# Warming the exponential table on ScalarE during the first image-token norm, with a one-column scratch tile

A Trainium2 kernel in raw Bass, reviewed for correctness before it was run.

## The reference

~~~python
import numpy as np
import jax
import jax.numpy as jnp
def _softmax(x, axis=-1):
    return jax.nn.softmax(x, axis=axis)
def _gelu(x):
    return jax.nn.gelu(x, approximate=True)
def _silu(x):
    return jax.nn.silu(x)
def _sigmoid(x):
    return jax.nn.sigmoid(x)
def _layernorm(x, axis=-1, eps=1e-05):
    m = jnp.mean(x, axis=axis, keepdims=True)
    v = jnp.var(x, axis=axis, keepdims=True)
    return (x - m) / jnp.sqrt(v + eps)
def _scatter_add(tgt, idx, src, axis=0):
    return tgt.at[idx].add(src)
def _segment_sum(src, seg, n):
    return jax.ops.segment_sum(src, seg, n)
kernel_name = 'mk_xattn_seq_d2_seqx_r4_21ef65'
def setup_inputs(seed: int=0):
    np.random.seed(seed)
    _w = jnp.asarray
    def _rec_inputs():
        import jax
        import jax.numpy as jnp
        _rk = jax.random.key(seed)
        x = -0.000719 + 1.001 * jax.random.normal(jax.random.fold_in(_rk, 1), (4, 512, 320), jnp.float32)
        _lenS = 512 - jax.random.randint(jax.random.fold_in(_rk, 7), (4,), 0, max(1, 512 // 4) + 1, jnp.int32)
        _lenS2 = 1024 - jax.random.randint(jax.random.fold_in(_rk, 8), (4,), 0, max(1, 1024 // 4) + 1, jnp.int32)
        _ctx_2048P = jax.random.normal(jax.random.fold_in(_rk, 11), (4, 16, 512), jnp.float32)
        _ctx_2048c = jax.random.dirichlet(jax.random.fold_in(_rk, 511), 0.3 * jnp.ones((16,), jnp.float32), (4, 1024))
        _ctx_2048t = jnp.einsum('bsk,bkd->bsd', _ctx_2048c, _ctx_2048P)
        _ctx_2048t = _ctx_2048t * jax.lax.rsqrt(jnp.mean(jnp.square(_ctx_2048t)) + 1e-12) * 0.953939
        ctx_2048 = 0.00257118 + 0.99863 * (_ctx_2048t + 0.3 * jax.random.normal(jax.random.fold_in(_rk, 611), (4, 1024, 512), jnp.float32))
        fside_S_0 = jax.random.uniform(jax.random.fold_in(_rk, 12), (512,), jnp.float32, 0.0, 0.999706)
        return (x, ctx_2048, fside_S_0)
    x, ctx_2048, fside_S_0 = _rec_inputs()
    def _L0_xattn_setup():
        import jax, jax.numpy as jnp
        import numpy as np
        HEADS = 20
        NUM_TOKENS = 4
        IP_SCALE = 1.0
        SEM_SCALE = 0.5
        RESCALE = 1.0
        EPS = 1e-12
        def _l2norm(x, axis=-1):
            n = jnp.sqrt(jnp.sum(x * x, axis=axis, keepdims=True))
            return x / jnp.maximum(n, EPS)
        key = jax.random.key(seed)
        ks = jax.random.split(key, 10)
        B, S, C = (2, 256, 320)
        T, E = (81, 512)
        inp = {'hidden_states': jax.random.normal(ks[0], (B, S, C), jnp.float32), 'encoder_hidden_states': jax.random.normal(ks[1], (B, T, E), jnp.float32), 'spatial_mask': jax.random.uniform(ks[2], (S,), jnp.float32), 'W_q': jax.random.normal(ks[3], (C, C), jnp.float32) * C ** (-0.5), 'W_k': jax.random.normal(ks[4], (E, C), jnp.float32) * E ** (-0.5), 'W_v': jax.random.normal(ks[5], (E, C), jnp.float32) * E ** (-0.5), 'W_k_ip': jax.random.normal(ks[6], (E, C), jnp.float32) * E ** (-0.5), 'W_v_ip': jax.random.normal(ks[7], (E, C), jnp.float32) * E ** (-0.5), 'W_out': jax.random.normal(ks[8], (C, C), jnp.float32) * C ** (-0.5), 'b_out': jnp.zeros((C,), jnp.float32)}
        return inp
    _L0_xattn_all = _L0_xattn_setup()
    _L0_xattn_in = {k: v for k, v in _L0_xattn_all.items() if k in ('W_q', 'W_k', 'W_v', 'W_k_ip', 'W_v_ip', 'W_out', 'b_out')}
    del _L0_xattn_all
    def _L1_xattn_setup():
        import jax, jax.numpy as jnp
        import numpy as np
        NUM_HEADS = 20
        TEXT_LEN = 77
        IP_SCALE = 1.0
        def _attend(q, k, v, sm_scale):
            scores = jnp.einsum('bhsd,bhld->bhsl', q, k) * sm_scale
            probs = jax.nn.softmax(scores, axis=-1)
            return jnp.einsum('bhsl,bhld->bhsd', probs, v)
        def _split_heads(x, h):
            b, s, c = x.shape
            return x.reshape(b, s, h, c // h).transpose(0, 2, 1, 3)
        def _merge_heads(x):
            b, h, s, d = x.shape
            return x.transpose(0, 2, 1, 3).reshape(b, s, h * d)
        key = jax.random.key(seed)
        ks = jax.random.split(key, 8)
        B, S, C, CC, L = (8, 1024, 320, 512, TEXT_LEN + 4)
        sd_q = 1.0 / np.sqrt(C)
        sd_kv = 1.0 / np.sqrt(CC)
        return {'hidden_states': jax.random.normal(ks[0], (B, S, C), jnp.float32), 'encoder_hidden_states': jax.random.normal(ks[1], (B, L, CC), jnp.float32), 'Wq': jax.random.normal(ks[2], (C, C), jnp.float32) * sd_q, 'Wk': jax.random.normal(ks[3], (C, CC), jnp.float32) * sd_kv, 'Wv': jax.random.normal(ks[4], (C, CC), jnp.float32) * sd_kv, 'Wk_ip': jax.random.normal(ks[5], (C, CC), jnp.float32) * sd_kv, 'Wv_ip': jax.random.normal(ks[6], (C, CC), jnp.float32) * sd_kv, 'Wo': jax.random.normal(ks[7], (C, C), jnp.float32) * sd_q, 'bo': jnp.zeros((C,), jnp.float32)}
    _L1_xattn_all = _L1_xattn_setup()
    _L1_xattn_in = {k: v for k, v in _L1_xattn_all.items() if k in ('Wq', 'Wk', 'Wv', 'Wk_ip', 'Wv_ip', 'Wo', 'bo')}
    del _L1_xattn_all
    return {'x': x, 'ctx_2048': ctx_2048, 'fside_S_0': fside_S_0, 'L0_xattn_W_q': _L0_xattn_in['W_q'], 'L0_xattn_W_k': _L0_xattn_in['W_k'], 'L0_xattn_W_v': _L0_xattn_in['W_v'], 'L0_xattn_W_k_ip': _L0_xattn_in['W_k_ip'], 'L0_xattn_W_v_ip': _L0_xattn_in['W_v_ip'], 'L0_xattn_W_out': _L0_xattn_in['W_out'], 'L0_xattn_b_out': _L0_xattn_in['b_out'], 'L1_xattn_Wq': _L1_xattn_in['Wq'], 'L1_xattn_Wk': _L1_xattn_in['Wk'], 'L1_xattn_Wv': _L1_xattn_in['Wv'], 'L1_xattn_Wk_ip': _L1_xattn_in['Wk_ip'], 'L1_xattn_Wv_ip': _L1_xattn_in['Wv_ip'], 'L1_xattn_Wo': _L1_xattn_in['Wo'], 'L1_xattn_bo': _L1_xattn_in['bo']}
def reference(x, ctx_2048, fside_S_0, L0_xattn_W_q, L0_xattn_W_k, L0_xattn_W_v, L0_xattn_W_k_ip, L0_xattn_W_v_ip, L0_xattn_W_out, L0_xattn_b_out, L1_xattn_Wq, L1_xattn_Wk, L1_xattn_Wv, L1_xattn_Wk_ip, L1_xattn_Wv_ip, L1_xattn_Wo, L1_xattn_bo):
    import jax
    import jax.numpy as jnp
    def _L0_xattn_ref(hidden_states, encoder_hidden_states, spatial_mask, W_q, W_k, W_v, W_k_ip, W_v_ip, W_out, b_out):
        import jax, jax.numpy as jnp
        import numpy as np
        HEADS = 20
        NUM_TOKENS = 4
        IP_SCALE = 1.0
        SEM_SCALE = 0.5
        RESCALE = 1.0
        EPS = 1e-12
        def _l2norm(x, axis=-1):
            n = jnp.sqrt(jnp.sum(x * x, axis=axis, keepdims=True))
            return x / jnp.maximum(n, EPS)
        B, S, C = hidden_states.shape
        H = HEADS
        Dh = C // H
        attn_scale = Dh ** (-0.5)
        residual = hidden_states
        text_ehs = encoder_hidden_states[:, :-NUM_TOKENS]
        ip_ehs = encoder_hidden_states[:, -NUM_TOKENS:]
        def heads(x):
            return x.reshape(B, -1, H, Dh).transpose(0, 2, 1, 3)
        q = heads(hidden_states @ W_q)
        k_t = heads(text_ehs @ W_k)
        v_t = heads(text_ehs @ W_v)
        scores_t = jnp.einsum('bhsd,bhtd->bhst', q, k_t) * attn_scale
        probs_t = jax.nn.softmax(scores_t, axis=-1)
        text_out = jnp.einsum('bhst,bhtd->bhsd', probs_t, v_t)
        text_out = text_out.transpose(0, 2, 1, 3).reshape(B, S, C)
        k_ip = heads(ip_ehs @ W_k_ip)
        v_ip = heads(ip_ehs @ W_v_ip)
        attn_scores = jnp.einsum('bhsd,bhnd->bhsn', q, k_ip) * attn_scale
        qsem = jnp.einsum('bhst,bte->bhse', probs_t, text_ehs)
        qsem = _l2norm(qsem)
        ip_n = _l2norm(ip_ehs)
        sem = jnp.einsum('bhse,bne->bhsn', qsem, ip_n)
        sem = jax.lax.stop_gradient(sem)
        fused = attn_scores + SEM_SCALE * sem
        probs_ip = jax.nn.softmax(fused, axis=-1)
        probs_ip = probs_ip * spatial_mask[None, None, :, None]
        ip_out = jnp.einsum('bhsn,bhnd->bhsd', probs_ip, v_ip)
        ip_out = ip_out.transpose(0, 2, 1, 3).reshape(B, S, C)
        out = text_out + IP_SCALE * ip_out
        out = out @ W_out + b_out
        out = out + residual
        return out / RESCALE
    def _L1_xattn_ref(hidden_states, encoder_hidden_states, Wq, Wk, Wv, Wk_ip, Wv_ip, Wo, bo):
        import jax, jax.numpy as jnp
        import numpy as np
        NUM_HEADS = 20
        TEXT_LEN = 77
        IP_SCALE = 1.0
        def _attend(q, k, v, sm_scale):
            scores = jnp.einsum('bhsd,bhld->bhsl', q, k) * sm_scale
            probs = jax.nn.softmax(scores, axis=-1)
            return jnp.einsum('bhsl,bhld->bhsd', probs, v)
        def _split_heads(x, h):
            b, s, c = x.shape
            return x.reshape(b, s, h, c // h).transpose(0, 2, 1, 3)
        def _merge_heads(x):
            b, h, s, d = x.shape
            return x.transpose(0, 2, 1, 3).reshape(b, s, h * d)
        residual = hidden_states
        B, S, C = hidden_states.shape
        H = NUM_HEADS
        D = C // H
        sm_scale = 1.0 / jnp.sqrt(jnp.asarray(D, hidden_states.dtype))
        text = encoder_hidden_states[:, :TEXT_LEN, :]
        ip = encoder_hidden_states[:, TEXT_LEN:, :]
        q = _split_heads(hidden_states @ Wq.T, H)
        k = _split_heads(text @ Wk.T, H)
        v = _split_heads(text @ Wv.T, H)
        out_text = _merge_heads(_attend(q, k, v, sm_scale))
        k_ip = _split_heads(ip @ Wk_ip.T, H)
        v_ip = _split_heads(ip @ Wv_ip.T, H)
        out_ip = _merge_heads(_attend(q, k_ip, v_ip, sm_scale))
        out = out_text + IP_SCALE * out_ip
        out = out @ Wo.T + bo
        return out + residual
    x = _L0_xattn_ref(x, ctx_2048, fside_S_0, L0_xattn_W_q, L0_xattn_W_k, L0_xattn_W_v, L0_xattn_W_k_ip, L0_xattn_W_v_ip, L0_xattn_W_out, L0_xattn_b_out)
    x = _L1_xattn_ref(x, ctx_2048, L1_xattn_Wq, L1_xattn_Wk, L1_xattn_Wv, L1_xattn_Wk_ip, L1_xattn_Wv_ip, L1_xattn_Wo, L1_xattn_bo)
    return x
_drawn_inputs = setup_inputs
def setup_inputs(seed=0):
    import zlib
    import numpy as np
    out = dict(_drawn_inputs(seed))
    spreads = {'L0_xattn_b_out': (0.0, 0.1), 'L1_xattn_bo': (0.0, 0.1)}
    factors = {}
    for name, (base, spread) in spreads.items():
        noise = np.random.default_rng([zlib.crc32(name.encode()), seed]).standard_normal(out[name].shape)
        drawn = base * np.exp(spread * noise) if base else spread * noise
        out[name] = jnp.asarray(drawn.astype(out[name].dtype))
    for name, factor in factors.items():
        out[name] = (out[name] * factor).astype(out[name].dtype)
    return out
~~~

## The kernel before

This version passed the check below.

Parts that the change does not touch are left out, as marked.

~~~python
import math
from collections import Counter, deque
from contextlib import ExitStack
import concourse.bass as bass
from concourse import mybir
ALU = mybir.AluOpType
ACT = mybir.ActivationFunctionType
F32 = mybir.dt.float32
F32R = mybir.dt.float32r
BF16 = mybir.dt.bfloat16
AX_X = mybir.AxisListType.X
P = 128
HEADS = 20
GROUP = 2
RING = 5
EPS = 1e-12
LOWEST = -3.0e38
SEM_SCALE = 0.5
LAG_UNITS = 124
WINDOW = 4
PRODUCTS = 6
IP, TEXT1 = 4, 77
KEY_EDGE = (IP, TEXT1)
Q_RUNS = ((0, 3, 0), (3, 5, 1), (5, 6, 2))
K_RUNS = ((0, 3), (3, 5), (5, 6))
VH = 22
VCOLS = 2 * VH
SEG = 256
V_SLOTS = 2
V1 = 33
CTX_COL = 17
SUM_COL = (16, 32)
P_SLOTS = 4
E_SLOTS = 3
SPACING = 2
BACKLOG = 5
MAX_SPAN = {"lead": (8, 4), "woven": (12, 9), "tail": (8, 14)}
ROWS_BEHIND = {"lead": 1, "woven": 3, "tail": 6}
BATCHES, PARTS = 4, 2
B, SQ, D, E, T = BATCHES * PARTS, 512 // PARTS, 320, 512, 1024
DH = D // HEADS
SCALE = float(DH) ** -0.5
NM = -(-D // P)
NE = E // P
NT = T // P
ST = SQ // P
HS = HEADS * ST
NG = HEADS // GROUP
MW = [min(P, D - P * m) for m in range(NM)]
UNITS = [(layer, b) for layer in range(2) for b in range(B)]
UNIT_KEYS = 2
NU = NT // UNIT_KEYS
LAST = 2 * B - 1
BLOCKS = [(P * m // DH, (P * m + MW[m]) // DH) for m in range(NM)]
PER_GROUP = GROUP * NU
LAST_LOWS = PER_GROUP
# ... lines 57 to 614 left out
                if h == 0:
                    drain()
                o.add("values", n, 0)
                values_due.append(n)
                if h == HEADS - 1:
                    urgent.append((n + 3, lambda u=u: unit_done(u)))
            if b % PARTS == PARTS - 1 and b + 1 < B and h == HEADS - 2 and c >= NU - 2:
                o.add("fetch", (b + 1) // PARTS, c - NU + 2)
            low_to(following + 1)
        else:
            if n >= tail:
                while values_due and n > tail:
                    o.add("values", values_due.popleft(), 1)
                score_to(n + 3)
                low_to(n + 2)
            o.note["head", n] = dict(o.latest_job)
            o.add("av1", n)
            hook(1 + (len(topq) + len(bgq)) // 8 if n < tail else 3)
        if n == 0:
            load_v(1)
            load_qk(2)
            load_qk(3)
        elif n == NU:
            o.add("load_bias")
        load_due(n + 1)
    rows_of(len(chunks) - 1)
    if forced:
        print("forced", forced)
    now[0] += 4
    while urgent:
        run_step()
    now[0] += 1
    run_all(*[t for job in jobs for t in job[1] if not isinstance(t, Pause)])
    last_close()
    settle()
    drain()
    return o, seq, chunks, tail
def cross_attention_pair(nc, a, out):
    o, seq, chunks, tail = plan()
    nth, job, bank_of, before, note = o.nth, o.job, o.bank, o.before, o.note
    layer_of = [UNITS[u][0] for _, u, _, _ in chunks]
    on_pool = [layer_of[n] == 1 and (n < tail or n % 8 != 4) and n < len(chunks) - LAST_LOWS for n in range(len(chunks))]
    low_nth, seen = [], [0, 0]
    for n in range(len(chunks)):
        seen[on_pool[n]] += 1
        low_nth.append(seen[on_pool[n]])
    heads0, heads1 = [0], [0]
    for n in range(len(chunks)):
        ends = chunks[n][3] == NU - 1
        heads0.append(heads0[-1] + (ends and layer_of[n] == 0))
        heads1.append(heads1[-1] + (ends and layer_of[n] == 1))
    group_nth = [sum(1 for x in range(g) if x % RING == g % RING) + 1 for g in range(len(seq))]
    qk_ready = [16 * 3 * x for x in group_nth]
    score_name = ["score0" if n < tail + 3 or (n - tail) % 2 else "acc1" for n in range(len(chunks))]
    score_before, latest_score = {}, {}
    for n, name in enumerate(score_name):
        score_before[n] = latest_score.get(name, -1)
        latest_score[name] = n
    out_name, out_before, latest_out = {}, {}, {}
    for n, (g, u, h, c) in enumerate(chunks):
        if UNITS[u][0] == 1 and c == 0:
            name = "acc0" if n >= tail and h % 2 else "av0"
            out_name[u, h], out_before[u, h] = name, latest_out.get(name)
            latest_out[name] = (u, h)
    rows_out = {}
    for s in o.steps:
        if s[0] == "l1_rows":
            rows_out[s] = len(rows_out) + 1
    ctx = ExitStack()
    with ctx:
        def sb(name, shape, dt=F32):
            return ctx.enter_context(nc.sbuf_tensor(name, shape, dt))
        def psum(name):
            return ctx.enter_context(nc.psum_tensor(name, [P, 512], F32))
        def sem(name):
            return ctx.enter_context(nc.semaphore(name))
        def scratch(name, shape, dt):
            return nc.dram_tensor(name, shape, dt, kind="Internal").ap()
        q_scr = scratch("q_scr", (2 * B, D, 6, SQ), BF16)
        k_scr = scratch("k_scr", (2 * BATCHES, D, 6, T), BF16)
        v_scr = scratch("v_scr", (2 * BATCHES, NT + 1, P, HEADS * VCOLS), F32)
        row_scr = scratch("row_scr", (6, 2, T), BF16)
        x1_scr = scratch("x1_scr", (B, D, SQ), F32)
        ident = sb("ident", [P, P])
        ones = sb("ones", [P, P])
        ones_col = sb("ones_col", [P, 1])
        ip_rows = sb("ip_rows", [P, 1])
        text_rows = sb("text_rows", [P, 1])
        head_block = sb("head_block", [HEADS * IP, D])
        mask_s = sb("mask_s", [P, PARTS * ST])
        bias = sb("bias", [P, 2, NM])
        w_o = [sb("w_o_hi", [P, NM, D], F32R), sb("w_o_lo", [P, NM, D], F32R)]
        w_q = [sb("w_q_hi", [P, NM, D], F32R), sb("w_q_lo", [P, NM, D], F32R)]
        w_q_raw, w_o_raw = sb("w_q_raw", [P, NM, D]), sb("w_o_raw", [P, NM, D])
        w_text = sb("w_text", [P, NE, D + IP])
        w_ip = sb("w_ip", [P, NE, D])
        x_raw = sb("x_raw", [P, NM, SQ])
        x_in = [sb("x_in_hi", [P, NM, SQ], F32R), sb("x_in_lo", [P, NM, SQ], F32R)]
        o_t = [sb("o_t_hi", [P, NM, SQ], F32R), sb("o_t_lo", [P, NM, SQ], F32R)]
        ctx_t = sb("ctx_t", [P, NE, T])
        tok_stage = sb("tok_stage", [P, 2, E])
        tok_v = sb("tok_v", [P, NT, 2, SEG + 2 * VCOLS], F32R)
        tok_lo = sb("tok_lo", [P, NT, E], F32R)
        q_ring = sb("q_ring", [102, RING, GROUP, SQ], BF16)
        k_ring = sb("k_ring", [102, RING, GROUP, T], BF16)
        v_ring = sb("v_ring", [P, V_SLOTS, GROUP * (NT + 1) * V1], F32R)
        prob = sb("prob", [P, E_SLOTS, 512])
        prob_hi = sb("prob_hi", [P, P_SLOTS, 512], F32R)
        prob_lo = sb("prob_lo", [P, P_SLOTS, 512], F32R)
        squares = sb("squares", [P, E], BF16)
        max_parts = sb("max_parts", [P, 2, GROUP, ST, 4])
        MR = GROUP * ST
        neg_pairs = sb("neg_pairs", [P, 2, 2, 2, MR, 2])
        row_parts = sb("row_parts", [P, 2, MR, 102], BF16)
        ident_bf = sb("ident_bf", [P, P], BF16)
        ip_scores = sb("ip_scores", [P, 2, ST, HEADS, IP])
        sum_sq = sb("sum_sq", [P, 2, ST, HEADS])
        out_rows = sb("out_rows", [P, 2, SQ])
        heads_out = [sb(f"heads_out{l}", [P, ST, HEADS, n]) for l, n in enumerate((VH, 2 * DH + 2))]
        first_v_text = heads_out[1].rearrange("p s h v -> p (s h v)")[:, 0:NE * (D + IP)].rearrange("p (c n) -> p c n", c=NE)
        ctx_ip_edge = sb("ctx_ip_edge", [P, NE, B // PARTS * IP])
        first_v_ip = prob[:].rearrange("p i s -> p (i s)")[:, 0:NE * D].rearrange("p (c n) -> p c n", c=NE)
        part_f = sb("part_f", [P, 2, 512])
        part_r = part_f
        row_const_f = [x[0:6, 0:2, :].rearrange("p i s -> p (i s)") for x in (prob, part_f)]
        part_bf = sb("part_bf", [P, 2, 3, 512], BF16)
        v_f = sb("v_f", [P, 2, D + IP])
        v_stage = sb("v_stage", [P, 2, HEADS, VCOLS], F32R)
        v_pairs = v_stage[:].rearrange("p i (x j) (k v) -> p i x (j k) v", j=2, v=VH)
        one_of = sb("one_of", [P, 4])
        val_raw = sb("val_raw", [P, 4, VCOLS])
        ip_sq = sb("ip_sq", [P, NE, IP])
        ip_n = sb("ip_n", [P, 2, IP])
        ip_rep = sb("ip_rep", [P, NE, HEADS, IP])
        v_block = sb("v_block", [HEADS * IP, 2, D])
        attn = sb("attn", [P, ST, HEADS, DH])
        w4 = sb("w4", [P, HS * IP])
        small = sb("small", [P, 6, HS])
        FUSED, TURNED = HS * IP, NM * SQ
        closing = sb("closing", [P, FUSED + SQ + TURNED])
        fused, probs_t = closing[:, 0:FUSED], closing[0:HEADS * IP, FUSED:FUSED + SQ]
        x_res = closing[:, FUSED + SQ:FUSED + SQ + TURNED].rearrange("p (m s) -> p m s", m=NM)
        acc_all = ctx.enter_context(nc.psum_tensor("acc", [P, 4, 512], F32))
        bank = {f"acc{i}": acc_all[:, i, :] for i in range(4)}
        bank.update({name: psum(name) for name in ("score0", "score1", "av0", "spare")})
        acc = [bank[f"acc{i}"] for i in range(4)]
        score = [bank[name] for name in score_name]
        s_row_f = sem("row_const_loaded")
        s_row_cast = sem("row_const_cast")
        s_row_scr = sem("row_scr_stored")
        s_const = sem("constants_loaded")
        s_mem = sem("memsets_done")
        s_x = sem("x_loaded")
        s_wq = sem("wq_loaded")
        s_wk = [sem("wk_text_loaded"), sem("wk_ip_loaded")]
        s_ctx = [sem(f"ctx_half{i}_loaded") for i in range(2)]
        s_edge = sem("edge_ctx_loaded")
        s_wv = sem("wv_loaded")
        s_wo = sem("wo_loaded")
        s_bias = sem("bias_loaded")
        s_hi = {name: sem(f"{name}_hi_done") for name in ("wq", "x", "wo")}
        s_lo = {name: sem(f"{name}_lo_done") for name in ("wq", "x", "wo")}
        s_turned = sem("o_t_hi_done")
        s_tok = [sem(f"tok_loaded{i}") for i in range(2)]
        s_qk = [sem(f"qk_ring_loaded{i}") for i in range(RING)]
        s_v0 = [sem(f"v_beside_tokens_loaded{i}") for i in range(2)]
        s_v = [sem(f"v_ring_loaded{i}") for i in range(V_SLOTS)]
        s_copied = sem("values_out_of_psum")
        s_values = sem("values_summed")
        s_part = [sem(f"part_stored{i}") for i in range(2)]
        s_vout = [sem(f"v_stored{i}") for i in range(2)]
        s_res = [sem(f"residual_loaded{i}") for i in range(NM)]
        s_xout = [sem(f"x_out_stored{i}") for i in range(NM)]
        s_score = sem("score_in_psum")
        s_main = sem("products_done")
        s_acc = sem("mix_in_psum")
        s_bg = sem("job_in_psum")
        s_exp = sem("prob_exp_done")
        s_sq = sem("squares_summed")
        s_out = sem("rows_out_of_psum")
        s_ip_root = sem("ip_norm_root")
        s_f_root = sem("fuse_root_done")
        s_f_exp = sem("fuse_exp_done")
        s_free = sem("job_out_of_psum")
        s_rows = sem("rows_out_of_psum_into_ring")
        s_low = [sem("prob_lo_dve"), sem("prob_lo_pool")]
        s_h0 = sem("split_first_done")
        s_r = sem("split_rest_done")
        s_h1 = sem("split_second_done")
        s_h2 = sem("split_third_done")
        s_v1 = sem("v_hi_done")
        s_v2 = sem("v_ones_done")
        s_v3 = sem("v_lo_done")
        s_vc = sem("v_ctx_hi_done")
        s_tokhi = sem("tok_hi_done")
        s_toklo = sem("tok_lo_done")
        s_neg = sem("neg_max_done")
        s_mx = sem("maxima_negated")
        s_parts = sem("neg_max_part_steps")
        s_comb = sem("combine_steps")
        s_fx = sem("fuse_exp_steps")
        s_fp = sem("fuse_probs_steps")
        s_ipsq = sem("ip_squares_done")
        s_ipsc = sem("ip_scale_steps")
        s_iprep = sem("ip_rep_done")
        s_first_v = sem("first_values_copied")
        x_nth = {s[1]: i for i, s in enumerate([s for s in o.steps if s[0] == "x_split"])}
        unit_nth = {s[1]: i for i, s in enumerate([s for s in o.steps if s[0] == "x_loads"])}
        wq_nth = {s[1]: i for i, s in enumerate([s for s in o.steps if s[0] == "wq_loads"])}
        wo_nth = {s[1]: i for i, s in enumerate([s for s in o.steps if s[0] == "wo_loads"])}
        turn_nth = {s[1:3]: i for i, s in enumerate([s for s in o.steps if s[0] == "turn" and s[3] == (ST if UNITS[s[1]][0] == 0 else 0)])}
        kv_unit_nth = {s[1]: i for i, s in enumerate([s for s in o.steps if s[0] == "kv_loads"])}
        split_i = {s[3]: s[4] for s in o.steps if s[0] == "split"}
        close0 = {s[1]: i for i, s in enumerate([s for s in o.steps if s[0] == "fuse_root"])}
        comb_base, comb_here, base = {}, {}, 0
        for s in o.steps:
            if s[0] in ("turn_head", "values"):
                comb_here[s] = base
            if s[0] == "combine":
                comb_base.setdefault(s[1], base)
                base += 2 if s[2] == 0 else 1
            elif s[0] == "combine_block":
                comb_base.setdefault(s[1], base)
                base += 2 if s[3] == 0 else 1
        ip_nth = {s[1]: i for i, s in enumerate([s for s in o.steps if s[0] == "ip_norm"])}
        head_end = {(u, h): n for n, (g, u, h, c) in enumerate(chunks) if c == NU - 1}
        tok_last = {(UNITS[u][1] // PARTS, UNIT_KEYS * r + k): n for n, (g, u, h, r) in enumerate(chunks)
                    if UNITS[u][0] == 0 and UNITS[u][1] % PARTS == PARTS - 1 and h == HEADS - 1 for k in range(UNIT_KEYS)}
        v_nth = {key: i for i, key in enumerate([key for key in job if key[0] == "v"])}
        vc_nth = {key: i for i, key in enumerate([key for key in v_nth if UNITS[key[1]][0] == 0])}
        close_nth, x_split_done, splits_seen = {}, {}, 0
        out_side_free, side_job = {}, [None, None]
        for s in o.steps:
            kind = s[0]
            if kind == "residual":
                close_nth.setdefault(s[1], len(close_nth))
                x_split_done[s] = splits_seen
            elif kind == "x_split":
                splits_seen += 1
            elif kind == "turn_head":
                side_job[s[2] % 2] = job[s]
            if s in rows_out:
                side = chunks[s[1]][2] % 2
                if side_job[side] is not None:
                    out_side_free[s] = side_job[side]
        raw_before = dict(zip(list(unit_nth)[1:], unit_nth))
        v_unit_nth = {s[1]: i for i, s in enumerate([s for s in o.steps if s[0] == "v_loads"])}
        out_of_psum, here = [], Counter()
        for key in job:
            who = "rows" if key[0] == "max_rows" else "other"
            here[who] += 1
            out_of_psum.append((s_rows if who == "rows" else s_free, here[who]))
        def columns_of(key):
            if key[0] == "q":
                return 0, SQ
            layer = UNITS[key[1]][0]
            if key[0] == "edge":
                return 0, B // PARTS * KEY_EDGE[layer]
            return (TEXT1 if layer and key[3] == 0 else 0), (512 - IP if layer == 0 and key[3] else 512)
        part_sums, part_waits = [[0], [0]], {}
        for s in [s for s in o.steps if s[0] == "lower"]:
# ... lines 876 to 894 left out
        COMBINED = (4, 8)
        LOW_SPLITS = {"wq_split_lo": "wq_split", "x_split_lo": "x_split", "wo_split_lo": "wo_split"}
        SPLITS = {"wq_split": ("wq", w_q_raw, w_q, wq_nth), "x_split": ("x", x_raw, x_in, x_nth), "wo_split": ("wo", w_o_raw, w_o, wo_nth)}
        LOADED = {"wq": s_wq, "x": s_x, "wo": s_wo}
# ... lines 899 to 1122 left out
                    for st in range(ST):
                        mm = e.transpose(bg[:, st * P:st * P + w], out_rows[0:w, side, st * P:(st + 1) * P], ident[0:w, 0:w])
                    mm.then_inc(s_bg, 1)
                elif kind == "probs_rows":
                    u = s[1]
                    e.wait_ge(s_fp, 4 * close0[u] + 4)
                    bg = bank_free(*s)
                    for st in range(ST):
                        mm = e.transpose(bg[0:HEADS * IP, st * P:(st + 1) * P], fused[:, st * HEADS * IP:(st + 1) * HEADS * IP], ident[:])
                    mm.then_inc(s_bg, 1)
                elif kind == "turn":
                    _, u, m, k = s
                    layer, b = UNITS[u]
                    w = MW[m]
                    key = ("turn", u, m)
                    if k == 0:
                        e.wait_ge(s_comb, comb_base[u] + (5 * (m + 1) if u == LAST else COMBINED[layer]))
                        if layer == 0:
                            e.wait_ge(*out_of_psum[job["probs_rows", u]])
                        bank_free(*key)
                    bg = bank[bank_of[key]]
                    fl = [attn[:, st, :, :].rearrange("p h d -> p (h d)")[:, P * m:P * m + w] for st in range(ST)]
                    if layer == 1:
                        for st in range(ST):
                            mm = e.transpose(bg[0:w, st * P:(st + 1) * P], fl[st], ident[:])
                        mm.then_inc(s_bg, 1)
                    elif k == 0:
                        e.matmul(bg[0:w, 0:SQ], v_block[:, batch_of(u) % 2, P * m:P * m + w], probs_t, start=True, stop=True)
                    else:
                        st = k - 1
                        mm = e.matmul(bg[0:w, st * P:(st + 1) * P], fl[st], ident[:], start=False, stop=True, skip_group_check=True)
                        if st == ST - 1:
                            mm.then_inc(s_bg, 1)
                elif kind == "finish":
                    _, u, m, k = s
                    layer, w, key = UNITS[u][0], MW[m], ("finish", u, m)
                    if u == LAST and m == 0:
                        e.wait_ge(*out_of_psum[job["turn", u, k]])
                    if k == 0:
                        if u < LAST:
                            e.wait_ge(*out_of_psum[job["turn", u, NM - 1]])
                        e.wait_ge(s_lo["wo"], 2 * wo_nth[u] + 2)
                        bank_free(*key)
                    for i, (wj, oj) in enumerate(((0, 0), (1, 0), (0, 1))):
                        mm = e.matmul(bank[bank_of[key]][0:w, 0:SQ], w_o[wj][0:MW[k], k, P * m:P * m + w], o_t[oj][0:MW[k], k, :],
                                      start=k == 0 and i == 0, stop=k == NM - 1 and i == 2)
                    if k == NM - 1:
                        mm.then_inc(s_bg, 1)
                if kind == "mix" and s[2] == 1 and s[3] == 1 and chunks[s[1]][3] == NU - 1:
                    heads_passed += 1
        @block.scalar
        def _(e):
            sq_count = 0
            for s in o.steps:
                kind = s[0]
                if kind == "score":
                    n = s[1]
                    ps, es = n % P_SLOTS, n % E_SLOTS
                    bank_s = score[n]
                    e.wait_ge(s_score, n + 1)
                    if n >= E_SLOTS:
                        m = n - E_SLOTS
                        e.wait_ge(s_low[on_pool[m]], low_nth[m])
                    e.activation(prob[:, es, :], bank_s[:, :], ACT.Exp, scale=SCALE)
                    if n >= P_SLOTS:
                        e.wait_ge(s_main, n - P_SLOTS + 1)
                    e.activation(prob_hi[:, ps, :], bank_s[:, :], ACT.Exp, scale=SCALE).then_inc(s_exp, 1)
                elif kind == "mix":
                    n, s2, k = s[1:]
                    g, u, h, r = chunks[n]
                    if r == NU - 1 and k == 1:
                        t0 = VCOLS * (1 - h % GROUP)
                        if s2 == 0:
                            e.wait_ge(s_acc, sq_count // 2 + 1)
                        else:
                            e.wait_ge(s_main, n + 1)
                        at = 0 if h % GROUP == 0 else SEG
                        if sq_count >= 4:
                            e.wait_ge(s_values, sq_count - 3)
                        e.activation(val_raw[:, sq_count % 4, :], acc[2 * s2 + v_turn[g] % 2][:, at:at + VCOLS], ACT.Copy).then_inc(s_copied, 1)
                        if sq_count:
                            e.wait_ge(s_sq, sq_count)
                        e.activation(squares.rearrange("p (x y) -> p x y", x=2),
                                     acc_all[:, 2 * s2:2 * s2 + 2, t0:t0 + SEG], ACT.Square,
                                     accum_out=sum_sq[:, u % 2, s2, h:h + 1]).then_inc(s_sq, 1)
                        sq_count += 1
                elif kind in SPLITS:
                    name, raw, (hi, lo), nth_of = SPLITS[kind]
                    u = s[1]
                    if name == "x" and UNITS[u][0] == 1:
                        raw = x_res
                        e.wait_ge(*out_of_psum[job["finish", u - B, NM - 1]])
                    else:
                        e.wait_ge(LOADED[name], 16 * NM * ((unit_nth if name == "x" else nth_of)[u] + 1))
                    if note[s] >= 0:
                        e.wait_ge(s_bg, note[s] + 1)
                    for h, f in zip(rows_of_chunks(hi), rows_of_chunks(raw)):
                        e.activation(h, f, ACT.Copy).then_inc(s_hi[name], 1)
                elif kind == "max_rows":
                    g = s[1]
                    layer, slot = UNITS[seq[g][0]][0], ring_of(g)
                    rows = slice(96, 96 + 3 * (layer + 1))
                    e.wait_ge(s_bg, job[s] + 1)
                    e.activation(q_ring[rows, slot, :, :].rearrange("p j t -> p (j t)"), bank[bank_of[s]][rows, :], ACT.Copy).then_inc(s_rows, 1)
                elif kind == "tokens":
                    _, b, c = s
                    e.wait_ge(s_tok[c % 2], 16 * (NT // 2 * b + c // 2 + 1))
                    if b:
                        e.wait_ge(s_main, tok_last[b - 1, c] + 1)
                    e.activation(tok_v[:, c, :, VCOLS:VCOLS + SEG], tok_stage[:, c % 2, :].rearrange("p (x y) -> p x y", x=2),
                                 ACT.Copy).then_inc(s_tokhi, 1)
                elif kind == "v_first":
                    i = v_nth["v", 0, s[1]]
                    e.wait_ge(s_v1, i + 1)
                    e.wait_ge(s_v2, i + 1)
                    e.wait_ge(s_v3, i + 1)
                    for j in range(GROUP):
                        at = j * (VCOLS + SEG)
                        e.activation(tok_v[:, s[1], 0, at:at + VCOLS], v_stage.bitcast(F32)[:, i % 2, j, :], ACT.Copy).then_inc(s_first_v, 1)
                elif kind == "l1_rows":
                    n = s[1]
                    g, u, h, c = chunks[n]
                    e.wait_ge(s_main, n + 1)
                    if s in out_side_free:
                        e.wait_ge(s_bg, out_side_free[s] + 1)
                    e.activation(out_rows[0:2 * V1, h % 2, :], bank[out_name[u, h]][0:2 * V1, 0:SQ], ACT.Copy).then_inc(s_out, 1)
                elif kind == "ip_norm":
                    u = s[1]
                    e.wait_ge(*out_of_psum[job[s]])
                    e.activation(ip_n[:, 1, :], ip_n[:, 0, :], ACT.Sqrt).then_inc(s_ip_root, 1)
                elif kind == "fuse_root":
                    u = s[1]
                    e.wait_ge(s_sq, ST * heads0[head_end[u, HEADS - 1] + 1])
                    e.activation(small[:, 3, :], sum_sq[:, u % 2, :, :].rearrange("p s h -> p (s h)"), ACT.Sqrt).then_inc(s_f_root, 1)
                elif kind == "fuse_probs" and s[2] == 0:
                    e.wait_ge(s_fx, 9 * close0[s[1]] + 9)
                    e.activation(fused, fused, ACT.Exp).then_inc(s_f_exp, 1)
        @block.vector
        def _(e):
            for s in o.steps:
                kind = s[0]
                if kind == "row_const":
                    e.wait_ge(s_row_f, 32)
                    for layer in range(2):
                        e.tensor_copy(k_ring[0:6, RING - 1, layer, :], row_const_f[layer]).then_inc(s_row_cast, 1)
                elif kind == "constants":
                    e.memset(ones[:], 1.0).then_inc(s_mem, 1)
                    e.memset(ones_col[:], 1.0).then_inc(s_mem, 1)
                    e.memset(out_rows[:], 0.0).then_inc(s_mem, 1)
                    e.memset(one_of[:, 0:4:3], 0.0)
                    e.memset(one_of[:, 1:3], 1.0).then_inc(s_mem, 1)
                    e.memset(v_stage.bitcast(F32)[:], 0.0).then_inc(s_mem, 1)
                    e.memset(row_parts[:], 0.0).then_inc(s_mem, 1)
                    e.memset(max_parts[:, 1, :, :, 1], LOWEST).then_inc(s_mem, 1)
                elif kind == "constant_parts":
                    e.wait_ge(s_const, 64)
                    e.tensor_scalar(text_rows[:], ip_rows[:], -1.0, 1.0, ALU.mult, ALU.add).then_inc(s_mem, 1)
                    e.tensor_copy(ident_bf[:], ident[:]).then_inc(s_mem, 1)
                elif kind == "low":
                    n = s[1]
                    if not on_pool[n]:
                        ps, es = n % P_SLOTS, n % E_SLOTS
                        e.wait_ge(s_exp, n + 1)
                        e.tensor_tensor(prob_lo[:, ps, :], prob[:, es, :], prob_hi.bitcast(F32)[:, ps, :],
                                        ALU.subtract).then_inc(s_low[0], 1)
                elif kind == "split":
                    _, u, m, key, i = s
                    w, (lo, hi) = MW[m], columns_of(key)
                    f = part_f[0:w, i % 2, lo:hi]
                    e.wait_ge(s_bg, job[key] + 1)
                    if i >= 2:
                        e.wait_ge(s_part[i % 2], part_waits[i])
                    e.tensor_copy(f, bank[bank_of[key]][0:w, lo:hi]).then_inc(s_free, 1)
                elif kind == "split_hi":
                    _, u, m, key, i = s
                    w, (lo, hi) = MW[m], columns_of(key)
                    e.wait_ge(*out_of_psum[job[key]])
                    e.tensor_copy(part_bf[0:w, i % 2, 0, lo:hi], part_f[0:w, i % 2, lo:hi]).then_inc(s_h0, 1)
                elif kind == "lower":
                    _, u, m, key, i = s
                    w, (lo, hi) = MW[m], columns_of(key)
                    e.wait_ge(s_r, i + 1)
                    e.tensor_copy(part_bf[0:w, i % 2, 1, lo:hi], part_r[0:w, i % 2, lo:hi]).then_inc(s_h1, 1)
                elif kind == "ip_squares":
                    u = s[1]
                    ip_cols = ctx_t[:, :, T - IP:T]
                    for i in range(2):
                        e.wait_ge(s_ctx[i], 16 * (kv_unit_nth[u] + 1))
                    e.tensor_tensor(ip_sq[:], ip_cols, ip_cols, ALU.mult).then_inc(s_ipsq, 1)
                    e.tensor_copy(ip_rep[:], ip_cols.rearrange("p c (o n) -> p c o n", o=1).broadcast_to([P, NE, HEADS, IP])).then_inc(s_iprep, 1)
                elif kind == "ip_norm":
                    u = s[1]
                    e.wait_ge(s_bg, job[s] + 1)
                    e.tensor_copy(ip_n[:, 0, :], bank[bank_of[s]][:, 0:IP]).then_inc(s_free, 1)
                elif kind == "ip_scale":
                    u = s[1]
                    i0 = 3 * ip_nth[u]
                    e.wait_ge(s_ip_root, ip_nth[u] + 1)
                    e.tensor_scalar(ip_n[:, 0, :], ip_n[:, 1, :], EPS, None, ALU.max).then_inc(s_ipsc, 1)
                    e.wait_ge(s_ipsc, i0 + 1)
                    e.reciprocal(ip_n[:, 1, :], ip_n[:, 0, :]).then_inc(s_ipsc, 1)
                    e.wait_ge(s_ipsc, i0 + 2)
                    if u:
                        e.wait_ge(s_bg, note[s] + 1)
                    e.tensor_tensor(v_weights(u)[0][:, :, D:D + IP], ctx_t[:, :, T - IP:T],
                                    ip_n[:, 1:2, :].broadcast_to([P, NE, IP]), ALU.mult).then_inc(s_ipsc, 1)
                elif kind == "ip_values":
                    u = s[1]
                    e.wait_ge(s_bg, job[s] + 1)
                    if ip_nth[u] == 0:
                        e.wait_ge(s_const, 64)
                    e.tensor_tensor(v_block[:, batch_of(u) % 2, :], bank[bank_of[s]][0:HEADS * IP, 0:D], head_block[:], ALU.mult).then_inc(s_free, 1)
                elif kind == "v" and s[3] == NE - 1:
                    _, u, blk, _ = s
                    key = ("v", u, blk)
                    i = v_nth[key]
                    layer = UNITS[u][0]
                    w = P
                    n = D + IP if layer == 0 else D
                    f = v_f[0:w, i % 2, :]
                    one = ones_col if layer == 0 or 0 < blk < NT else (ip_rows if blk == 0 else text_rows)
                    e.wait_ge(s_bg, job[key] + 1)
                    if i >= 2:
                        e.wait_ge(s_vout[i % 2], 16 * (i // 2))
                    if 2 <= i < NT + 2:
                        e.wait_ge(s_first_v, 2 * (i - 1))
                    if i == 0:
                        e.wait_ge(s_const, 64)
                        e.wait_ge(s_mem, 6)
                    e.tensor_scalar(f[:, 0:n], bank[bank_of[key]][0:w, 0:n], one[0:w, 0:1], None, ALU.mult).then_inc(s_free, 1)
                elif kind == "v_hi":
                    _, u, blk = s
                    key = ("v", u, blk)
                    i = v_nth[key]
                    f = v_f[:, i % 2, :]
                    e.wait_ge(*out_of_psum[job[key]])
                    if UNITS[u][0] == 1:
                        e.tensor_copy(v_stage[:, i % 2, :, 0:DH], f[:, 0:D].rearrange("p (h d) -> p h d", d=DH)).then_inc(s_v1, 1)
                    else:
                        v4 = v_pairs[:, i % 2]
                        e.tensor_copy(v4[:, :, 1:3, 0:DH], f[:, 0:D].rearrange("p (x j d) -> p x j d", j=2, d=DH)).then_inc(s_v1, 1)
                        ctx_ip = f[:, D:D + IP].rearrange("p (a b n) -> p a b n", a=1, b=1).broadcast_to([P, HEADS // 2, 2, IP])
                        e.tensor_copy(v4[:, :, 1:3, CTX_COL:CTX_COL + IP], ctx_ip).then_inc(s_vc, 1)
                elif kind == "v_rest":
                    _, u, blk = s
                    key = ("v", u, blk)
                    i = v_nth[key]
                    one = ones_col if 0 < blk < NT else (ip_rows if blk == 0 else text_rows)
                    if UNITS[u][0] == 1:
                        e.tensor_copy(v_stage[:, i % 2, :, 2 * DH:2 * DH + 1],
                                      one[:, 0:1].rearrange("p (a b) -> p a b", a=1).broadcast_to([P, HEADS, 1])).then_inc(s_v2, 1)
                    else:
                        v4, v4f = v_pairs[:, i % 2], v_pairs.bitcast(F32)[:, i % 2]
                        ctx_ip = v_f[:, i % 2, D:D + IP].rearrange("p (a b n) -> p a b n", a=1, b=1).broadcast_to([P, HEADS // 2, 2, IP])
                        e.tensor_copy(v4[:, :, :, DH], one_of[:].rearrange("p (a k) -> p a k", a=1).broadcast_to([P, HEADS // 2, 4]))
                        e.wait_ge(s_vc, vc_nth[key] + 1)
                        e.tensor_tensor(v4[:, :, 0:4:3, CTX_COL:CTX_COL + IP], ctx_ip, v4f[:, :, 1:3, CTX_COL:CTX_COL + IP], ALU.subtract).then_inc(s_v2, 1)
                elif kind == "values":
                    n, s2 = s[1:]
                    g, u, h, r = chunks[n]
                    turn = ST * heads0[n] + s2
# ... lines 1384 to 1777 left out
def kernel(**inputs):
# ... lines 1779 to 1783 left out
    B, S, D = x.shape
    T = c.shape[1]
# ... lines 1786 to 1806 left out
    aps = {k: nc.dram_tensor(f"in_{k}", v.shape, F32, kind="ExternalInput").ap() for k, v in arrays.items()}
    out = nc.dram_tensor("out_T", (B, D, S), F32, kind="ExternalOutput").ap()
# ... lines 1809 to 1812 left out
~~~

## The change

The first image-token norm runs a Sqrt on ScalarE, and the attention loop that follows needs Exp, so ScalarE must switch activation tables between them. The change issues a throwaway one-column Exp right after that Sqrt for unit 0. The table switch then happens while other engines are still preparing values, not in front of the first score chunk. The result goes to a new scratch tile, `exp_table`, that nothing reads.

~~~diff
--- before.py
+++ after.py
@@ -741,8 +741,9 @@
         v_f = sb("v_f", [P, 2, D + IP])
         v_stage = sb("v_stage", [P, 2, HEADS, VCOLS], F32R)
         v_pairs = v_stage[:].rearrange("p i (x j) (k v) -> p i x (j k) v", j=2, v=VH)
         one_of = sb("one_of", [P, 4])
+        exp_table = sb("exp_table", [P, 1])
         val_raw = sb("val_raw", [P, 4, VCOLS])
         ip_sq = sb("ip_sq", [P, NE, IP])
         ip_n = sb("ip_n", [P, 2, IP])
         ip_rep = sb("ip_rep", [P, NE, HEADS, IP])
@@ -1249,8 +1250,10 @@
                 elif kind == "ip_norm":
                     u = s[1]
                     e.wait_ge(*out_of_psum[job[s]])
                     e.activation(ip_n[:, 1, :], ip_n[:, 0, :], ACT.Sqrt).then_inc(s_ip_root, 1)
+                    if u == 0:
+                        e.activation(exp_table[:], ip_n[:, 0, 0:1], ACT.Exp)
                 elif kind == "fuse_root":
                     u = s[1]
                     e.wait_ge(s_sq, ST * heads0[head_end[u, HEADS - 1] + 1])
                     e.activation(small[:, 3, :], sum_sq[:, u % 2, :, :].rearrange("p s h -> p (s h)"), ACT.Sqrt).then_inc(s_f_root, 1)
~~~

## The check

The check is the build for the chip, then a run in the instruction-level simulator with its race detector on. The run must end, and the outputs must be finite and agree with the reference within bounds. The ways it can end:

A. it passes
B. a data race: two accesses to the same memory (SBUF, PSUM or DRAM) that nothing orders, a PSUM bank conflict among them
C. a semaphore race: a wait that different increments can meet, or an increment or clear that is not ordered with a wait and can change what the wait sees
D. deadlock or hang: instructions wait on each other for ever, whether the build finds the cycle, the simulator stops, or the run times out
E. NaN or inf turns up in an output or on the way
F. wrong values: finite, but they differ from the reference by more than the check allows
G. a read of memory that was never written or still holds another tile's data, or an access out of bounds
H. the build refuses the kernel: no space, an operand or instruction that the hardware rules do not allow, or a check of the builder such as low-precision accumulation
I. the chip stops the program with an error

## The review, before the run

The change adds one SBUF tensor and one ScalarE instruction, which runs once. The things to check are the operand it reads, the tile it writes, the counts around it, space and numerics.

**Operand `ip_n[:, 0, 0:1]`, earlier write.** VectorE fills the column in `ip_norm` with `e.tensor_copy(ip_n[:, 0, :], bank[bank_of[s]][:, 0:IP]).then_inc(s_free, 1)`. ScalarE waits on `out_of_psum[job[s]]` before the Sqrt, and the Exp follows on the same engine. The bytes are written and visible, so there is no uninitialised read.

**Operand `ip_n[:, 0, 0:1]`, next write.** VectorE's `ip_scale` waits for `s_ip_root` at `ip_nth[u] + 1`, which is 1 for unit 0. It then runs `e.tensor_scalar(ip_n[:, 0, :], ip_n[:, 1, :], EPS, None, ALU.max)`, which overwrites all of `ip_n[:, 0, :]`, including the column the Exp reads.

The increment that releases this write sits on the Sqrt: `e.activation(ip_n[:, 1, :], ip_n[:, 0, :], ACT.Sqrt).then_inc(s_ip_root, 1)`. Before the change, the Sqrt was ScalarE's last reader of row 0 in that step, so its completion was the right signal.

The Exp is now a later reader, issued after that increment and carrying no increment of its own. VectorE can pass the wait when the Sqrt completes, while the Exp is waiting for its table or running. No other wait in `ip_scale` before this write mentions ScalarE. The `s_ipsc` and `note[s]` waits come after the write, and the `note` wait is skipped when `u` is 0. So the Exp's read and the `tensor_scalar` write are unordered.

The window is wide. The Trainium skill, "ScalarE: Activation LUTs", puts exp and sqrt in different table sets, with about 2.7 µs for a switch. A four-column VectorE operation should normally fit inside that. That the Exp result is discarded does not remove the conflict.

**Numerics of the throwaway value.** Row 0 holds the sum of squares over 512 context features with mean square near 1, so several hundred. fp32 exp overflows above about 88.7, so reading the old value writes inf into `exp_table`. If VectorE's write lands first, the column holds a norm near 22 and exp is about 1e10, which is finite. Nothing reads `exp_table`, so inf cannot reach an output. It matters only if intermediate results are checked for finiteness and the Exp wins the race. With a table switch in front of it, the Exp more likely reads the later value.

**Destination `exp_table`.** It has one writer, one write and no reader, and it aliases no other tile. Safe.

**Semaphore counts.** The Exp increments nothing. `s_ip_root` still rises once per `ip_norm`, and `ip_scale` still waits for `ip_nth[u] + 1`. No new wait appears, so there is no new cycle and no hang.

**Order on ScalarE.** `if u == 0` fires once. Later Exp and Sqrt calls are unaffected apart from which table is loaded.

**PSUM.** The new instruction touches no bank.

**Shapes and dtypes.** `[P, 1]` fp32 in and `[P, 1]` fp32 out. Both are legal.

**Space.** The visible `sb` allocations sum to about 212.4 KB per partition, against about 208 KiB usable by the Trainium skill, "SBUF — State Buffer". A 4-byte column, even padded to 32 bytes, still fits, with a few hundred bytes left.

**Output values.** `tensor_scalar`, the reciprocal and the products after it depend on the Sqrt result alone, so the final numbers should be unchanged.

The place that deserves the least trust is the Exp's read of `ip_n[:, 0, 0:1]` after `s_ip_root` has already been given. Putting the increment on the Exp would order it. So would reading a column that nobody rewrites.

Chances: A 5%, B 75%, C 1%, D 1%, E 14%, F 1%, G 1%, H 2%, I 0%.

Forecast: B

## The result

The version produced NaN or inf.

~~~text
NonfiniteError: dt.float32@ip_n_set:[[8, 128], [1, 1]]_acted has 128 nonfinite elements, 100%
~~~

## The repair

A later version passed the same check. Against the failing version:

~~~diff
--- before.py
+++ after.py
@@ -1246,19 +1246,20 @@
                     e.wait_ge(s_main, n + 1)
                     if s in out_side_free:
                         e.wait_ge(s_bg, out_side_free[s] + 1)
                     e.activation(out_rows[0:2 * V1, h % 2, :], bank[out_name[u, h]][0:2 * V1, 0:SQ], ACT.Copy).then_inc(s_out, 1)
                 elif kind == "ip_norm":
                     u = s[1]
                     e.wait_ge(*out_of_psum[job[s]])
                     e.activation(ip_n[:, 1, :], ip_n[:, 0, :], ACT.Sqrt).then_inc(s_ip_root, 1)
                     if u == 0:
-                        e.activation(exp_table[:], ip_n[:, 0, 0:1], ACT.Exp)
+                        e.wait_ge(s_mem, 2)
+                        e.activation(exp_table[:], ones_col[:], ACT.Exp, scale=0.0)
                 elif kind == "fuse_root":
                     u = s[1]
                     e.wait_ge(s_sq, ST * heads0[head_end[u, HEADS - 1] + 1])
                     e.activation(small[:, 3, :], sum_sq[:, u % 2, :, :].rearrange("p s h -> p (s h)"), ACT.Sqrt).then_inc(s_f_root, 1)
                 elif kind == "fuse_probs" and s[2] == 0:
                     e.wait_ge(s_fx, 9 * close0[s[1]] + 9)
                     e.activation(fused, fused, ACT.Exp).then_inc(s_f_exp, 1)
         @block.vector
         def _(e):
~~~

## Why

The fault is the operand of the added instruction:

`e.activation(exp_table[:], ip_n[:, 0, 0:1], ACT.Exp)`

It follows `e.activation(ip_n[:, 1, :], ip_n[:, 0, :], ACT.Sqrt)`. The Sqrt reads row 0 and writes row 1, so row 0 still holds what VectorE copied from PSUM: a sum of squares, not a norm.

**Arithmetic.** Each context token has 512 features. The mixture part is scaled to a mean square of 0.953939² ≈ 0.91, and the noise adds 0.09, so a typical row sums to about 512.

Tokens vary, so a low case is worth working out. For 16 Dirichlet weights of 0.3, the mean sum of squared weights is 1.3/5.8 ≈ 0.224, and the least possible value is 1/16. Even that least case gives roughly 0.91 × 0.0625/0.224 × 512 + 46 ≈ 176. fp32 exp overflows above about 88.7, so the Exp gives inf for every plausible token.

**The message.** `ip_n_set:[[8, 128], [1, 1]]_acted` describes 128 partitions at a step of 8 elements, one element each. The tile `ip_n` is `[P, 2, IP]`, so its row is 2 × 4 = 8 elements. The Sqrt reads four columns, so a one-column activation on `ip_n` can only be the new Exp. That `_acted` names the activation's result is an inference from the name.

All 128 elements fail together, which fits a norm that every partition needs, as `ip_n[:, 1:2, :].broadcast_to([P, NE, IP])` shows. Had VectorE's `tensor_scalar` overwritten row 0 first, the column would have held a norm of a few tens at most, and exp of that is finite. So the simulator's Exp read the old value.

**A second defect.** `s_ip_root` is raised by the Sqrt, and `ip_scale` then overwrites row 0 with no wait on the Exp. In the lines shown nothing orders that read and that write. The run reported the non-finite result. Whether the race detector would have objected afterwards is not settled.

**Repair.** The new line is `e.activation(exp_table[:], ones_col[:], ACT.Exp, scale=0.0)`. It no longer reads `ip_n`, so both the overflow and the unordered read are gone. This is a cure: the warm-up still runs an Exp at the same point, on an input whose value is known.

`e.wait_ge(s_mem, 2)` belongs to the new operand. In the lines shown, the first two increments of `s_mem` are VectorE's, on the memsets of `ones` and `ones_col`, so a count of 2 means that `ones_col` is written.

With 1.0 as input, `scale=0.0` is not needed to keep the result finite, since exp(1) ≈ 2.72 (not run). Keeping the old operand and only adding `scale=0.0` should also have removed the inf, since 0 × a finite sum is 0, but it would have left the unordered read (not run).

The evidence does not settle whether the early table switch saves any time.

## On a chip

Probably only the checker objects: `exp_table` has no reader in the lines shown, so neither the inf nor a racing read of the old or new column could reach an output. This rests on the code; the skill page on ScalarE's activation tables describes infinite inputs as ordinary per-function special results and mentions no trap on an infinite result, and no run on a chip is shown.

## The review in hindsight

The review found the cause and chose another letter. It worked out "fp32 exp overflows above about 88.7, so reading the old value writes inf into `exp_table`", then gave that outcome 14% and the race 75%.

The step that went wrong is "With a table switch in front of it, the Exp more likely reads the later value." It carried a chip latency over to the simulator without evidence that the simulator delays the operand read that way. Program order pointed the other way. The Exp is ScalarE's next instruction after the Sqrt, with no wait between them, while VectorE can start its overwrite only after the Sqrt's increment reaches it.

The other step is "It matters only if intermediate results are checked for finiteness", which is true as written but was left open, although letter E of the check names a NaN or inf "on the way". The overflow needs only the old value and ordinary inputs, and it appears as the Exp executes. A race report needs the conflicting write to be seen as well. That made the inf the likelier first event.

The race reasoning itself stands on the printed code: the increment is on the Sqrt, and the added reader comes after it. The run neither confirmed nor refuted it. The space count and the semaphore counts were sound.

## What to carry to other kernels

A throwaway instruction still computes: put the real size of its input through the function, because the simulator here rejected an inf in a tile that no shown line reads. Give a warm-up an operand of known value that no later line rewrites, and wait for the write that fills it. When a reader is added after an instruction that carries the release increment, check whether that increment still covers the last read. When two defects sit on one line, ask which shows itself first in program order before leaning on chip latencies.
